# Attention phase: a third stage buffer and a two-window lead for the ScalarE one-hot, with gather indices read straight from the edge-key table

A Trainium2 kernel in raw Bass, reviewed for correctness before it was run.

## The reference

~~~python
import numpy as np
import jax
import jax.numpy as jnp
def _softmax(x, axis=-1):
    return jax.nn.softmax(x, axis=axis)
def _gelu(x):
    return jax.nn.gelu(x, approximate=True)
def _silu(x):
    return jax.nn.silu(x)
def _sigmoid(x):
    return jax.nn.sigmoid(x)
def _layernorm(x, axis=-1, eps=1e-05):
    m = jnp.mean(x, axis=axis, keepdims=True)
    v = jnp.var(x, axis=axis, keepdims=True)
    return (x - m) / jnp.sqrt(v + eps)
def _scatter_add(tgt, idx, src, axis=0):
    return tgt.at[idx].add(src)
def _segment_sum(src, seg, n):
    return jax.ops.segment_sum(src, seg, n)
kernel_name = 'mk_gnn_resnorm_d2_gnn_r32_f4468b'
def setup_inputs(seed: int=0):
    np.random.seed(seed)
    _w = jnp.asarray
    def _rec_inputs():
        import jax
        import jax.numpy as jnp
        _gk = jax.random.key(seed)
        x = -0.000202 + 1 * jax.random.normal(jax.random.fold_in(_gk, 1), (3125, 128), jnp.float32)
        src = jax.random.randint(jax.random.fold_in(_gk, 2), (100000,), 0, 3125, jnp.int32)
        dst = jnp.minimum((3125 * jax.random.uniform(jax.random.fold_in(_gk, 3), (100000,)) ** 2.0).astype(jnp.int32), 99999)
        _o = jnp.argsort(dst, stable=True)
        src = src[_o]
        dst = dst[_o]
        return (x, src, dst)
    x, src, dst = _rec_inputs()
    def _L0_gnn_setup():
        import jax, jax.numpy as jnp
        import numpy as np
        N_NODES = 50000
        N_EDGES = 25000
        IN_FEAT = 128
        UNITS = 128
        EPS = 1e-07
        LEAKY_SLOPE = 0.2
        key = jax.random.key(seed)
        k1, k2, k3, k4 = jax.random.split(key, 4)
        node_states = jax.random.normal(k1, (N_NODES, IN_FEAT), dtype=jnp.float32)
        edges = jax.random.randint(k2, (N_EDGES, 2), 0, N_NODES, dtype=jnp.int64)
        kernel = jax.random.normal(k3, (IN_FEAT, UNITS), dtype=jnp.float32) * 0.05
        kernel_attention = jax.random.normal(k4, (2 * UNITS, 1), dtype=jnp.float32) * 0.05
        return {'node_states': node_states, 'edges': edges, 'kernel': kernel, 'kernel_attention': kernel_attention}
    _L0_gnn_all = _L0_gnn_setup()
    _L0_gnn_in = {k: v for k, v in _L0_gnn_all.items() if k in ('kernel', 'kernel_attention')}
    del _L0_gnn_all
    def _L1_gnn_setup():
        import jax, jax.numpy as jnp
        import numpy as np
        N_NODES = 50000
        N_EDGES = 25000
        NODE_DIM = 128
        HIDDEN = 256
        def _glorot(key, shape):
            fan_in, fan_out = (shape[0], shape[1])
            lim = np.sqrt(6.0 / (fan_in + fan_out)).astype(np.float32)
            return jax.random.uniform(key, shape, jnp.float32, -lim, lim)
        key = jax.random.key(seed)
        ks = jax.random.split(key, 12)
        node_features = jax.random.normal(ks[0], (N_NODES, NODE_DIM), jnp.float32)
        edge_index = jax.random.randint(ks[1], (2, N_EDGES), 0, N_NODES, jnp.int64)
        return {'node_features': node_features, 'edge_index': edge_index, 'Wm1': _glorot(ks[2], (2 * NODE_DIM, HIDDEN)), 'bm1': jnp.zeros((HIDDEN,), jnp.float32), 'Wm2': _glorot(ks[3], (HIDDEN, HIDDEN)), 'bm2': jnp.zeros((HIDDEN,), jnp.float32), 'Wm3': _glorot(ks[4], (HIDDEN, NODE_DIM)), 'bm3': jnp.zeros((NODE_DIM,), jnp.float32), 'Wn1': _glorot(ks[5], (2 * NODE_DIM, HIDDEN)), 'bn1': jnp.zeros((HIDDEN,), jnp.float32), 'Wn2': _glorot(ks[6], (HIDDEN, NODE_DIM)), 'bn2': jnp.zeros((NODE_DIM,), jnp.float32)}
    _L1_gnn_all = _L1_gnn_setup()
    _L1_gnn_in = {k: v for k, v in _L1_gnn_all.items() if k in ('Wm1', 'bm1', 'Wm2', 'bm2', 'Wm3', 'bm3', 'Wn1', 'bn1', 'Wn2', 'bn2')}
    del _L1_gnn_all
    return {'x': x, 'src': src, 'dst': dst, 'L0_gnn_kernel': _L0_gnn_in['kernel'], 'L0_gnn_kernel_attention': _L0_gnn_in['kernel_attention'], 'L1_gnn_Wm1': _L1_gnn_in['Wm1'], 'L1_gnn_bm1': _L1_gnn_in['bm1'], 'L1_gnn_Wm2': _L1_gnn_in['Wm2'], 'L1_gnn_bm2': _L1_gnn_in['bm2'], 'L1_gnn_Wm3': _L1_gnn_in['Wm3'], 'L1_gnn_bm3': _L1_gnn_in['bm3'], 'L1_gnn_Wn1': _L1_gnn_in['Wn1'], 'L1_gnn_bn1': _L1_gnn_in['bn1'], 'L1_gnn_Wn2': _L1_gnn_in['Wn2'], 'L1_gnn_bn2': _L1_gnn_in['bn2']}
def reference(x, src, dst, L0_gnn_kernel, L0_gnn_kernel_attention, L1_gnn_Wm1, L1_gnn_bm1, L1_gnn_Wm2, L1_gnn_bm2, L1_gnn_Wm3, L1_gnn_bm3, L1_gnn_Wn1, L1_gnn_bn1, L1_gnn_Wn2, L1_gnn_bn2):
    import jax
    import jax.numpy as jnp
    def _L0_gnn_ref(node_states, edges, kernel, kernel_attention):
        import jax, jax.numpy as jnp
        import numpy as np
        N_NODES = 50000
        N_EDGES = 25000
        IN_FEAT = 128
        UNITS = 128
        EPS = 1e-07
        LEAKY_SLOPE = 0.2
        n_nodes = node_states.shape[0]
        units = kernel.shape[1]
        h = node_states @ kernel
        edge_states = h[edges].reshape(edges.shape[0], 2 * units)
        scores = jax.nn.leaky_relu(edge_states @ kernel_attention, negative_slope=LEAKY_SLOPE)[:, 0]
        scores_exp = jnp.exp(jnp.clip(scores, -2.0, 2.0))
        tgt = edges[:, 0]
        denom = jax.ops.segment_sum(scores_exp, tgt, num_segments=n_nodes)
        alpha = scores_exp / (denom[tgt] + EPS)
        neigh = h[edges[:, 1]]
        out = jax.ops.segment_sum(neigh * alpha[:, None], tgt, num_segments=n_nodes)
        return out
    def _L1_gnn_ref(node_features, edge_index, Wm1, bm1, Wm2, bm2, Wm3, bm3, Wn1, bn1, Wn2, bn2):
        import jax, jax.numpy as jnp
        import numpy as np
        N_NODES = 50000
        N_EDGES = 25000
        NODE_DIM = 128
        HIDDEN = 256
        def _glorot(key, shape):
            fan_in, fan_out = (shape[0], shape[1])
            lim = np.sqrt(6.0 / (fan_in + fan_out)).astype(np.float32)
            return jax.random.uniform(key, shape, jnp.float32, -lim, lim)
        num_nodes = node_features.shape[0]
        row, col = (edge_index[0], edge_index[1])
        msg_in = jnp.concatenate([node_features[row], node_features[col]], axis=-1)
        h = jax.nn.relu(msg_in @ Wm1 + bm1)
        h = jax.nn.relu(h @ Wm2 + bm2)
        messages = h @ Wm3 + bm3
        agg = jax.ops.segment_sum(messages, col, num_segments=num_nodes)
        count = jax.ops.segment_sum(jnp.ones((messages.shape[0],), messages.dtype), col, num_segments=num_nodes)
        agg = agg / jnp.clip(count, 1.0)[:, None]
        node_in = jnp.concatenate([node_features, agg], axis=-1)
        upd = jax.nn.relu(node_in @ Wn1 + bn1) @ Wn2 + bn2
        return node_features + upd
    edge_index = jnp.stack([src, dst])
    edge_index_t = jnp.stack([src, dst], axis=1)
    x = _layernorm(x + _L0_gnn_ref(x, edge_index_t, L0_gnn_kernel, L0_gnn_kernel_attention), axis=-1)
    x = _layernorm(x + _L1_gnn_ref(x, edge_index, L1_gnn_Wm1, L1_gnn_bm1, L1_gnn_Wm2, L1_gnn_bm2, L1_gnn_Wm3, L1_gnn_bm3, L1_gnn_Wn1, L1_gnn_bn1, L1_gnn_Wn2, L1_gnn_bn2), axis=-1)
    return x
_drawn_inputs = setup_inputs
def setup_inputs(seed=0):
    import zlib
    import numpy as np
    out = dict(_drawn_inputs(seed))
    spreads = {'L1_gnn_bm1': (0.0, 0.788),
     'L1_gnn_bm2': (0.0, 0.356),
     'L1_gnn_bm3': (0.0, 0.312),
     'L1_gnn_bn1': (0.0, 0.1),
     'L1_gnn_bn2': (0.0, 0.1)}
    factors = {}
    for name, (base, spread) in spreads.items():
        noise = np.random.default_rng([zlib.crc32(name.encode()), seed]).standard_normal(out[name].shape)
        drawn = base * np.exp(spread * noise) if base else spread * noise
        out[name] = jnp.asarray(drawn.astype(out[name].dtype))
    for name, factor in factors.items():
        out[name] = (out[name] * factor).astype(out[name].dtype)
    return out
~~~

## The kernel before

This version passed the check below.

Parts that the change does not touch are left out, as marked.

~~~python
import concourse.bass as bass
from concourse import mybir
from contextlib import ExitStack
P = 128
N = 3125
D = 128
H = 256
E = 100000
NBLK, BLK = 25, 125
TILES = 784
QROWS, QTILES = 112, 7
ACT_TILES = 4
REAL_ROWS = E // (QTILES * P)
REST = E - REAL_ROWS * QTILES * P
PAD_DST = N
LOAD_ROWS = ((0, 96), (96, REAL_ROWS))
ROW_PARTS = ((0, 112), (112, BLK))
WIN = 25
SBLK, SW = 5, 625
WM = WIN * SBLK
ROWS_A = 16
NWIN = N // WIN
WPB = BLK // WIN
GATHERED = 2
HEAD = GATHERED + 1
TPT = 2
RING = 4
KEYS = TILES + 6
HEADS = 3
ROWS_AT = HEADS + 1
PACK = 1024
PR = 4
BPT = 4
TURNS_A = (NBLK - 1) // BPT
BANK_BLKS = 3
CH = -(-NBLK // BANK_BLKS)
CUT_CH = 5
PROB_CUT = CUT_CH * BANK_BLKS * BLK
BANKS_AT = (0, 0, 0, 0, 1, 1, 1, 2, 2, 2)
PROB_CUTS = ((0, PROB_CUT), (PROB_CUT, N))
WEIGH_AT = (2, 4)
LEAKY_AT = (3, 4)
SHIFT_AT = 2
EXP_AT = 0
LOW_AT = 1
CAP_AT = 4
GT = 4
GE = GT * P
GROUPS = TILES // GT
GW = 42
GWM = 3 * GW
GUN = 4
NPAD = N + 1 + GW
STEPS = (N + GW) // GW + 1
EPS_ALPHA = 1e-07
EPS_LN = 1e-05
SLOPE = 0.2
CLIP = 2.0
# ... lines 59 to 63 left out
ALU = mybir.AluOpType
ACT = mybir.ActivationFunctionType
AX = mybir.AxisListType
def bounded(value, low, high):
    return value.with_bounds(min_val=low, max_val=high)
class Counted:
    def __init__(self, ctx, nc, name):
        self.sem = ctx.enter_context(nc.semaphore(name))
# ... lines 72 to 76 left out
def index_tables(nc, src, dst, x, w0, att, T, scr_tile, scr_dst, scr_win, scr_pass, scr_eye, table_b):
    with ExitStack() as ctx:
        def sb(name, shape, dt):
            return ctx.enter_context(nc.sbuf_tensor(name, shape, dt))
        EL = QTILES * P
# ... lines 82 to 114 left out
        KB = 3
        psK = [ctx.enter_context(nc.psum_tensor(f"psK{i}", [P, 512], fp32)) for i in range(KB)]
        psT = [ctx.enter_context(nc.psum_tensor(f"psT{i}", [P, 512], fp32)) for i in range(4)]
        keys_read = ctx.enter_context(nc.semaphore("keys_read"))
        w_in = ctx.enter_context(nc.semaphore("w_in"))
        x_in = ctx.enter_context(nc.semaphore("x_in"))
        k_turned = ctx.enter_context(nc.semaphore("k_turned"))
        k_copied = ctx.enter_context(nc.semaphore("k_copied"))
        ka_done = ctx.enter_context(nc.semaphore("ka_done"))
        wk_ready = ctx.enter_context(nc.semaphore("wk_ready"))
        a1b_ready = ctx.enter_context(nc.semaphore("a1b_ready"))
        x_turned = ctx.enter_context(nc.semaphore("x_turned"))
        x_copied = ctx.enter_context(nc.semaphore("x_copied"))
        h_done = ctx.enter_context(nc.semaphore("h_done"))
        h_copied = ctx.enter_context(nc.semaphore("h_copied"))
        s1_done = ctx.enter_context(nc.semaphore("s1_done"))
        s1_copied = ctx.enter_context(nc.semaphore("s1_copied"))
        iota_done = ctx.enter_context(nc.semaphore("iota_done"))
        dst_edges_in = ctx.enter_context(nc.semaphore("dst_edges_in"))
        src_edges_in = ctx.enter_context(nc.semaphore("src_edges_in"))
        padded = ctx.enter_context(nc.semaphore("padded"))
        keys_ready = ctx.enter_context(nc.semaphore("keys_ready"))
        keys_turned = ctx.enter_context(nc.semaphore("keys_turned"))
        tile_range = ctx.enter_context(nc.semaphore("tile_range"))
        range_out = ctx.enter_context(nc.semaphore("range_out"))
        range_back = ctx.enter_context(nc.semaphore("range_back"))
        dst16_ready = ctx.enter_context(nc.semaphore("dst16_ready"))
        dst16_out = ctx.enter_context(nc.semaphore("dst16_out"))
        windows_ready = ctx.enter_context(nc.semaphore("windows_ready"))
        groups_ready = ctx.enter_context(nc.semaphore("groups_ready"))
        windows_out = ctx.enter_context(nc.semaphore("windows_out"))
        tables_out = ctx.enter_context(nc.semaphore("tables_out"))
        tables_back = ctx.enter_context(nc.semaphore("tables_back"))
        passes_done = ctx.enter_context(nc.semaphore("passes_done"))
        step_done = Counted(ctx, nc, "step_done")
        eye_ready = ctx.enter_context(nc.semaphore("eye_ready"))
        eye_out = ctx.enter_context(nc.semaphore("eye_out"))
        zpad_ready = ctx.enter_context(nc.semaphore("zpad_ready"))
        zpad_out = ctx.enter_context(nc.semaphore("zpad_out"))
        block = ctx.enter_context(nc.Block())
        @block.gpsimd
        def _(pool):
# ... lines 157 to 162 left out
            for k in range(SBLK):
                pool.affine_select(out=eye[:, k, :], in_=ones_n[:, :], compare_op=ALU.is_equal, fill=0.0, base=k * BLK,
                                   pattern=[[-1, SW + 1]], channel_multiplier=1).then_inc(eye_ready, 1)
            for out, pattern, base, mult in ((up1[:, :], [[1, TILES]], 1, 0), (down[:, :], [[-1, TILES]], TILES, 0),
                                             (edge[:, :], [[WIN, 2]], 0, WIN),
# ... lines 168 to 177 left out
        def _(sp):
# ... lines 179 to 194 left out
            sp.wait_ge(range_out, 32)
            sp.dma_start(mmb[:, :, :], scr_tile.rearrange("c (o t) -> o c t", o=1).broadcast_to([P, 2, TILES])).then_inc(range_back, 16)
            for c in range(2):
                sp.dma_start(gmm[:, c, :, :], scr_tile[c, :].rearrange("(q r k) -> q r k", r=2, k=GT)).then_inc(range_back, 16)
            sp.wait_ge(eye_ready, 1 + SBLK)
            for a, z in ROW_PARTS:
                sp.dma_start(scr_eye.rearrange("(k p) n -> p k n", p=BLK)[a:z, :, :], eye[a:z, :, :]).then_inc(eye_out, 16)
# ... lines 202 to 211 left out
            sp.wait_ge(windows_out, 16)
            sp.dma_start(T.win_tab[0:1, 0:NWIN], scr_win.rearrange("(o n) -> o n", o=1)).then_inc(tables_back, 16)
            sp.wait_ge(tables_out, 32)
            sp.dma_start(base_all[:, :], scr_pass[1:2, :].broadcast_to([P, GROUPS])).then_inc(tables_back, 16)
# ... lines 216 to 221 left out
        def _(dve):
            def step(ins):
                dve.wait_ge(step_done.sem, step_done.inc(ins))
            dve.memset(e_dst[LOAD_ROWS[1][0]:QROWS, :], PAD_DST).then_inc(padded, 1)
            dve.memset(e_src[LOAD_ROWS[1][0]:QROWS, :], 0).then_inc(padded, 1)
            step(dve.memset(T.edge_keys[:, :, TILES:KEYS], -1.0))
            step(dve.memset(T.row_keys[:, 1, KEYS - 1:KEYS], -1))
            step(dve.memset(T.win_tab[:, NWIN:NWIN + WPB], 0))
            step(dve.memset(T.n_idx[:, TILES:KEYS], 0))
            dve.wait_ge(dst_edges_in, 48)
            step(dve.tensor_copy(keys[:, 3, :], e_dst[:, :]))
            by_tile = keys[:, 3, :].rearrange("q (k p) -> q k p", p=P)
            dve.tensor_reduce(mm[:, 0, :], by_tile, AX.X, ALU.min)
            step(dve.tensor_reduce(mm[:, 1, :], by_tile, AX.X, ALU.max))
            dve.sem_inc(tile_range, 1)
# ... lines 237 to 240 left out
            step(dve.tensor_copy(blkf[:, :], e_blk[:, :]))
            dve.scalar_tensor_tensor(keys[:, 1, :], blkf[:, :], -float(SW), keys[:, 2, :], ALU.mult, ALU.add).then_inc(keys_ready, 1)
            dve.scalar_tensor_tensor(keys[:, 0, :], keys[:, 3, :], float(SBLK), blkf[:, :], ALU.mult, ALU.add).then_inc(keys_ready, 1)
            dve.tensor_copy(dst16[:, :], keys[:, 3, :]).then_inc(dst16_ready, 1)
            dve.wait_ge(iota_done, 6)
# ... lines 246 to 267 left out
                                     psK[k % KB][:, 0:4 * QROWS].rearrange("p (c q) -> p c q", c=4)))
            dve.wait_ge(wk_ready, 2)
            dve.tensor_scalar(a1b[:, :], onesf[:, :], wk[:, D:D + 1], None, ALU.mult).then_inc(a1b_ready, 1)
            dve.wait_ge(keys_read, ACT_TILES)
            step(dve.tensor_copy(T.row_keys[:, 0, :], T.edge_keys[:, 0, :]))
            step(dve.tensor_copy(T.row_keys[:, 1, 0:KEYS - 1], T.edge_keys[:, 0, 1:KEYS]))
            step(dve.tensor_copy(T.n_idx[:, 0:TILES], T.edge_keys[:, 1, 0:TILES]))
            dve.wait_ge(tables_back, 64)
            step(dve.tensor_copy(T.base_i[0:1, :], T.base_row[0:1, :]))
            step(dve.tensor_reduce(T.passes_f[0:1, :], prow[0:1, :], AX.X, ALU.max))
            step(dve.tensor_copy(T.passes_i[0:1, :], T.passes_f[0:1, :]))
            step(dve.tensor_tensor(T.edge_keys[:, 3, 0:TILES].rearrange("p (g k) -> p g k", k=GT),
                                   T.edge_keys[:, 3, 0:TILES].rearrange("p (g k) -> p g k", k=GT),
# ... lines 281 to 316 left out
        def _(act):
            act.wait_ge(k_turned, 1)
            act.activation(wT[:, :], psT[0][:, 0:P], ACT.Copy).then_inc(k_copied, 1)
            act.activation(wk[:, 0:D], w_sb[:, :], ACT.Copy).then_inc(wk_ready, 1)
            for b in range(NBLK):
                act.wait_ge(x_turned, b + 1)
                act.activation(xT[:, b * BLK:(b + 1) * BLK], psT[1 + b % 3][:, 0:BLK], ACT.Copy).then_inc(x_copied, 1)
                if b == 3:
                    act.wait_ge(ka_done, 1)
                    act.activation(wk[:, D:D + 2], psT[0][:, 256:258], ACT.Copy).then_inc(wk_ready, 1)
            for k in range(ACT_TILES):
                act.wait_ge(keys_turned, k + 1)
                act.activation(T.edge_keys[:, :, 0:TILES].rearrange("p c (q k) -> p c q k", k=QTILES)[:, :, :, k],
                               psK[k % KB][:, 0:4 * QROWS].rearrange("p (c q) -> p c q", c=4), ACT.Copy).then_inc(keys_read, 1)
            for b in range(NBLK):
                act.wait_ge(h_done, b + 1)
                act.activation(T.hx[:, b + 1, :], psT[b % 4][0:BLK, 0:D + 2], ACT.Copy).then_inc(h_copied, 1)
            for c in range(7):
                n0, n1 = c * 512, min(N, (c + 1) * 512)
                act.wait_ge(s1_done, c + 1)
                act.activation(T.s1r[:, n0:n1], psT[c % 4][:, 0:n1 - n0], ACT.Copy).then_inc(s1_copied, 1)
            act.activation(T.s2_low[:, :], T.hx[:, 1:NBLK + 1, D + 1], ACT.Copy, bias=CLIP, scale=SLOPE)
            act.activation(T.s2_up[:, :], T.hx[:, 1:NBLK + 1, D + 1], ACT.Copy, bias=CLIP)
            act.activation(T.hx[:, :, D:D + 1], onesf[0:BLK, 0:NBLK + 1].rearrange("p (b o) -> p b o", o=1), ACT.Copy)
def attention(nc, T, scr_eye, wm1, bm1, table_a, table_b):
    with ExitStack() as ctx:
        def sb(name, shape, dt):
            return ctx.enter_context(nc.sbuf_tensor(name, shape, dt))
        def sem(name):
            return ctx.enter_context(nc.semaphore(name))
        W2 = D + 1
        SWE, WME = SW + 1, WM + 1
        HALF = SWE // 2
        xn = T.x1
        hx, s1r = T.hx, T.s1r
        cnt = sb("cnt", [P, 2, N], fp32)
        pr = sb("pr", [BLK, PR, N], fp32)
        acc = sb("acc", [BLK, NBLK, W2], fp32)
        head_m = sb("head_m", [P, HEADS, WME, HEAD], bf16)
        head_n = sb("head_n", [P, HEADS, GATHERED, SWE], bf16)
        third_n = sb("third_n", [P, 2, SWE], bf16)
        apart = sb("apart", [P, SWE], bf16)
        ring_m = sb("ring_m", [P, RING, WME, TPT], bf16)
        ring_n = sb("ring_n", [P, RING, TPT, SWE], bf16)
        block_keys = sb("block_keys", [P, 2, 2 * KEYS], i16)
        row_at = sb("row_at", [P, ROWS_AT, GATHERED], i32)
        caps = sb("caps", [BLK, 2], fp32)
        stage = sb("stage", [P, 2, SWE], fp32)
        psC = [ctx.enter_context(nc.psum_tensor(f"psC{i}", [P, 2, 512], fp32)) for i in range(2)]
        psO = [ctx.enter_context(nc.psum_tensor(f"psO{i}", [P, 512], fp32)) for i in range(2)]
        psX = ctx.enter_context(nc.psum_tensor("psX", [P, 512], fp32))
        psD = ctx.enter_context(nc.psum_tensor("psD", [P, 512], fp32))
        banks = [psO[0], psO[1], psX, psD]
        NB = 3
        PAIRS = -(-NBLK // 2)
        DM = 4
        DCUTS = -(-WIN // DM)
# ... lines 374 to 390 left out
        gathered = [[sem(f"row_in{i}_{k}") for k in range(GATHERED)] for i in range(HEADS)]
        ring_ready = [sem(f"ring_ready{i}") for i in range(TPT)]
        keys_shifted = sem("keys_shifted")
        ring_free = sem("ring_free")
        window_summed = sem("window_summed")
        bank_read = sem("bank_read")
        stage_out = [sem(f"stage_out{i}") for i in range(2)]
        sp_order = sem("sp_order_a")
        pool_order = sem("pool_order_a")
        low_ready = sem("low_ready")
        capped_ready = sem("capped_ready")
        leaky_ready = sem("leaky_ready")
        exp_ready = sem("exp_ready")
# ... lines 404 to 467 left out
                    if u == 3:
                        load(t, v, 4, 5)
                        load(t, v, 5, 7)
            return body
        @block.sync
        def _(sp):
            for s in range(2):
                sp.sem_inc(stage_out[s], 32)
            def body(t, v):
                for u in range(WPB):
                    w = (v + 1) * WPB + u
                    if u == 0:
                        sp.wait_ge(prob_ready, (t * BPT + v + 2) * 2)
                        sp.sem_inc(sp_order, 1)
                    sp.wait_ge(bank_read, t * (BPT * WPB) + w + 3)
                    sp.sem_inc(sp_order, 1)
                    sp.dma_start(cnt[u * WIN:u * WIN + ROWS_A, (v + 1) % 2, :], stage[0:ROWS_A * SBLK, w % 2, 0:SW]).then_inc(stage_out[w % 2], 16)
                    sp.dma_start(cnt[u * WIN + ROWS_A:(u + 1) * WIN, (v + 1) % 2, :], stage[ROWS_A * SBLK:WM, w % 2, 0:SW]).then_inc(stage_out[w % 2], 16)
            blocks(sp, body)
            sp.wait_ge(prob_ready, 4 + 2 * (NBLK - 1))
            sp.dma_start(w.rearrange("p (c h) -> p c h", c=2), wm1.rearrange("(c f) h -> f c h", c=2)).then_inc(loaded, 16)
            sp.dma_start(b1, bm1.rearrange("(o h) -> o h", o=1).broadcast_to([P, H])).then_inc(loaded, 16)
            for g in range(PAIRS):
                blks = pair(g)
# ... lines 492 to 504 left out
        def _(pool):
# ... lines 506 to 511 left out
            def pick():
# ... lines 513 to 515 left out
                pool.affine_select(out=mask[:, :], in_=mask[:, :], compare_op=ALU.is_ge, fill=0.0, base=0,
                                   pattern=[[-SBLK, WIN]], channel_multiplier=1).then_inc(mask_ready, 1)
                pool.wait_ge(mask_ready, 3)
                pool.affine_select(out=mask[:, :], in_=mask[:, :], compare_op=ALU.is_ge, fill=0.0, base=SBLK - 1,
                                   pattern=[[SBLK, WIN]], channel_multiplier=-1).then_inc(mask_ready, 1)
            regs = [pool.alloc_register(f"pool_win{i}") for i in range(WPB)]
            def rows_of(w, u):
                first = pool.snap(pool.snap(regs[u % WPB], min_val=0, max_val=PACK * TILES) >> 10, min_val=0, max_val=TILES - 1)
                pool.tensor_copy(row_at[:, w % ROWS_AT, :], T.n_idx[:, bass.ds(first, GATHERED)]).then_inc(row_ready, 1)
            pool.reg_load(regs[0:1], T.win_tab[0:1, 0:1])
            rows_of(0, 0)
            def body(t, v):
                made = t * (BPT * WPB) + (v + 1) * WPB + 1
                pool.reg_load(regs[1:WPB], T.win_tab[0:1, bass.ds(made, WPB - 1)])
                pool.reg_load(regs[0:1], T.win_tab[0:1, bass.ds(made + WPB - 1, 1)])
                for u in range(WPB):
                    w = (v + 1) * WPB + u
                    pool.wait_ge(row_ready, t * (BPT * WPB) + w + 1)
                    pool.wait_ge(head_free, t * (BPT * WPB) + w + 1)
                    pool.sem_inc(pool_order, 1)
                    for s in range(GATHERED):
                        pool.indirect_dma_start(head_n[:, w % HEADS, s, :], None, scr_eye,
                                                bass.IndirectOffsetOnAxis(ap=row_at[:, w % ROWS_AT, s:s + 1], axis=0)).then_inc(gathered[w % HEADS][s], 16)
                    rows_of(w + 1, u + 1)
                    if v == -1 and u == 1:
# ... lines 541 to 546 left out
            pool.tensor_tensor(spread, node_inv[:, :].rearrange("p (o w) -> p o w", o=1).broadcast_to([WIN, WIN, NWIN]),
                               T.ident[0:WIN, 0:WIN].rearrange("p (m o) -> p m o", o=1).broadcast_to([WIN, WIN, NWIN]), ALU.mult).then_inc(spread_ready, 1)
            for g in range(PAIRS):
                s, i = g % NB, len(pair(g))
# ... lines 551 to 553 left out
        def _(pe):
# ... lines 555 to 558 left out
            def sum_chunk(t, v, c):
                n = (v // 2) * CH + c
                if c in (0, CUT_CH):
                    pe.wait_ge(prob_ready, (t * BPT + 2 * (v // 2)) * 2 + (5 if c == 0 else 6))
                pe.wait_ge(chunk_added, t * (2 * CH) + n + (1 if t == 0 else 1 + len(banks) - 2))
                bank = banks[n % len(banks)] if t == 0 else psO[n % 2]
# ... lines 565 to 569 left out
                last.then_inc(chunk_done, 1)
            def head(t, v, u, first):
                w = (v + 1) * WPB + u
                bank = psC[w % 2]
                for c in chunks_at(v, u):
                    sum_chunk(t, v, c)
                pe.wait_ge(bank_read, t * (BPT * WPB) + w + 1)
                pe.wait_ge(head_ready, t * (BPT * WPB) + w + 1)
                for s in range(GATHERED):
                    pe.wait_ge(gathered[w % HEADS][s], 16 * (w // HEADS) + 16)
                    for k in range(2):
                        last = pe.matmul(bank[0:WME, k, 0:HALF], head_m[:, w % HEADS, :, s], head_n[:, w % HEADS, s, k * HALF:(k + 1) * HALF],
# ... lines 582 to 590 left out
                                         start=False, stop=True, skip_group_check=True)
                last.then_inc(ring_free, 1)
            def after(t, v, u):
                w = (v + 1) * WPB + u
                pe.wait_ge(third_ready, t * (BPT * WPB) + w + 2)
                for k in range(2):
                    last = pe.matmul(psC[w % 2][0:WME, k, 0:HALF], head_m[:, w % HEADS, :, GATHERED], third_n[:, w % 2, k * HALF:(k + 1) * HALF],
                                     start=False, stop=True, skip_group_check=True)
                last.then_inc(window_summed, 1)
            blocks(pe, windows(pe, "pe", head, tile, after))
            pe.wait_ge(mask_ready, 4)
            pe.wait_ge(bank_read, NWIN + 2)
            pe.wait_ge(chunk_added, 2 * TURNS_A * CH + len(banks))
            pe.matmul(psD[0:WIN, 0:NWIN], mask[0:WM, :], T.edges_of[0:WM, :], start=True, stop=True).then_inc(nodes_summed, 1)
            for c in range(2):
                sum_chunk(TURNS_A, 0, c)
# ... lines 607 to 632 left out
                              start=True, stop=True).then_inc(edges_summed, 1)
        @block.scalar
        def _(act):
            act.sem_inc(bank_read, 2)
            regs = [act.alloc_register(f"act_win{i}") for i in range(WPB)]
            def apart_of(u, made):
                third = act.snap(act.snap(regs[u % WPB], min_val=0, max_val=PACK * TILES) >> 10, min_val=0, max_val=TILES - 1) + GATHERED
                act.wait_ge(third_ready, made + 1)
                act.activation(apart[:, :], T.iota_n[:, :], ACT.Square, bias=T.edge_keys[:, 1, bass.ds(third, 1)], scale=-1.0).then_inc(apart_ready, 1)
            def third_hot(w, made):
                act.wait_ge(apart_ready, made + 1)
                act.activation(third_n[:, w % 2, :], apart[:, :], ACT.Relu, bias=1.0, scale=-1.0).then_inc(third_ready, 1)
            def exp(b):
                slot = pr[:, (b + 1) % PR, :]
                act.wait_ge(capped_ready, b + 1)
                act.activation(slot, slot, ACT.Exp, bias=caps[:, 1:2], scale=-1.0).then_inc(exp_ready, 1)
            act.reg_load(regs[0:1], T.win_tab[0:1, 0:1])
            act.sem_inc(third_ready, 1)
            apart_of(0, 0)
            third_hot(0, 0)
            def body(t, v):
                slot = pr[:, (v + 2) % PR, :]
                b = t * BPT + v + 1
                made = t * (BPT * WPB) + (v + 1) * WPB + 1
                act.reg_load(regs[1:WPB], T.win_tab[0:1, bass.ds(made, WPB - 1)])
                act.reg_load(regs[0:1], T.win_tab[0:1, bass.ds(made + WPB - 1, 1)])
                for u in range(WPB):
                    w = (v + 1) * WPB + u
                    apart_of(u + 1, made + u)
                    act.wait_ge(window_summed, t * (BPT * WPB) + w + 1 + HEADS)
                    act.wait_ge(stage_out[w % 2], t * (BPT * WPB * 16) + 32 * (w // 2) + 32)
                    act.activation(stage[0:WME, w % 2, :].rearrange("p (k n) -> p k n", k=2), psC[w % 2][0:WME, :, 0:HALF], ACT.Copy,
                                   accum_out=T.edges_of[0:WME, bass.ds(t * (BPT * WPB) + w, 1)]).then_inc(bank_read, 1)
                    third_hot(w + 1, made + u)
                    if u == EXP_AT and v >= 0:
                        exp(v)
                    if u == LOW_AT:
                        if v >= 0:
                            act.wait_ge(chunk_done, t * (2 * CH) + (v // 2) * CH + CH)
                        else:
                            act.wait_ge(caps_ready, 2)
                        act.activation(slot, s1r[0:BLK, :], ACT.Relu, bias=T.s2_low[:, bass.ds(b, 1)], scale=SLOPE).then_inc(low_ready, 1)
                    if u == CAP_AT:
                        act.wait_ge(leaky_ready, (t * BPT + v + 2) * 2)
                        act.activation(slot, slot, ACT.Relu, bias=caps[:, 0:1], scale=-1.0).then_inc(capped_ready, 1)
            blocks(act, body)
            exp(NBLK - 1)
            for c in range(CH + 3):
                if 2 <= c <= DCUTS + 1:
                    a, z = some_nodes(c - 2)
                    act.wait_ge(edges_summed, c - 1)
                    act.activation(T.inv.rearrange("p (w m) -> p m w", m=WIN)[:, a:z, :],
                                   psD[:, 0:(z - a) * NWIN].rearrange("p (m w) -> p m w", w=NWIN), ACT.Copy).then_inc(edges_read, 1)
                for g in pairs_of(c - 3):
                    s, i = g % NB, len(pair(g))
                    act.wait_ge(rest_ready[1], g + 1)
                    act.activation(b_st[:, s, 0:i, 2, :], rest[:, s, 0:i, :], ACT.Copy).then_inc(part_ready[2], 1)
                if c < CH:
                    bs = slice(chunk(c)[0], chunk(c)[-1] + 1)
                    act.wait_ge(var_ready, c + 1)
                    act.activation(T.std[:, bs], T.den[:, bs], ACT.Sqrt).then_inc(std_ready, 1)
                if 1 <= c <= CH:
                    a, z = chunk(c - 1)[0] * BLK, (chunk(c - 1)[-1] + 1) * BLK
                    act.wait_ge(x_turned, c)
                    act.activation(T.x1T[:, a:z], psX[:, 0:z - a], ACT.Copy).then_inc(x_copied, 1)
                for g in pairs_of(c - 2):
                    s, i = g % NB, len(pair(g))
                    act.wait_ge(rest_ready[0], g + 1)
                    act.activation(b_st[:, s, 0:i, 1, :], rest[:, s, 0:i, :], ACT.Copy).then_inc(part_ready[1], 1)
                for g in pairs_of(c - 1):
                    s, i = g % NB, len(pair(g))
                    act.wait_ge(ab_done, g + 1)
                    if g >= NB:
                        act.wait_ge(b_out[s], 32 * (g // NB))
                    act.activation(b_st[:, s, 0:i, 0, :], psC[g % 2][0:BLK, 1, 0:i * H].rearrange("p (b h) -> p b h", h=H), ACT.Copy).then_inc(part_ready[0], 1)
        @block.vector
        def _(dve):
# ... lines 710 to 723 left out
            def leaky(t, v, part):
                cols = slice(*PROB_CUTS[part])
                slot = pr[:, (v + 2) % PR, cols]
                if part == 0:
                    dve.wait_ge(low_ready, t * BPT + v + 2)
                dve.scalar_tensor_tensor(slot, s1r[0:BLK, cols], T.s2_up[:, bass.ds(t * BPT + v + 1, 1)], slot, ALU.add, ALU.max).then_inc(leaky_ready, 1)
            def weigh(t, v, part):
                slot = pr[:, (v + 1) % PR, slice(*PROB_CUTS[part])]
                if part == 0:
                    for s in range(2):
                        stored = ((v + 1) * WPB - 1 - s) // 2 + 1
                        dve.wait_ge(stage_out[s], t * (BPT * WPB * 16) + 32 * stored + 32)
                    dve.wait_ge(exp_ready, t * BPT + v + 1)
                dve.tensor_tensor(slot, slot, cnt[0:BLK, v % 2, slice(*PROB_CUTS[part])], ALU.mult).then_inc(prob_ready, 1)
            def shift_keys(v):
                dve.tensor_scalar(block_keys[:, (v + 2) % 2, :], block_keys[:, (v + 1) % 2, :], -float(WM * WPB), None, ALU.add).then_inc(keys_shifted, 1)
            def hot_rows(at, n, v, u, tiles):
                keys = block_keys[:, (v + 1) % 2, bass.ds(n + (n & 1) * (KEYS - 1), tiles)].rearrange("p (o s) -> p o s", o=1)
                iota = T.iota_m if tiles == TPT else T.iota_h
                return dve.tensor_tensor(at, iota[:, u, :, :], keys.broadcast_to([P, WME, tiles]), ALU.is_equal)
            def head(t, v, u, first):
                w = (v + 1) * WPB + u
                if u == 0:
                    dve.wait_ge(keys_shifted, t * BPT + v + 2)
                dve.wait_ge(window_summed, t * (BPT * WPB) + w + 1)
                hot_rows(head_m[:, w % HEADS, :, :], first, v, u, HEAD).then_inc(head_ready, 1)
            def tile(n, now, slot, t, v, u):
                dve.wait_ge(ring_free, now)
                hot_rows(ring_m[:, bass.ds(slot, 1), :, :].rearrange("p o m s -> p (o m) s"), n, v, u, TPT)
                for s in range(TPT):
                    dve.tensor_scalar(ring_n[:, bass.ds(slot, 1), s, :].rearrange("p o n -> p (o n)"), T.iota_n[:, :],
                                      T.edge_keys[:, 1, bass.ds(n + s, 1)], None, ALU.is_equal).then_inc(ring_ready[s], 1)
            def after(t, v, u):
                if v >= 0 and u in WEIGH_AT:
# ... lines 758 to 768 left out
            dve.wait_ge(nodes_summed, 1)
            dve.tensor_scalar(node_has[:, :], psD[0:WIN, 0:NWIN], 1.0, None, ALU.min).then_inc(spread_ready, 1)
            dve.tensor_scalar(node_inv[:, :], psD[0:WIN, 0:NWIN], 1.0, None, ALU.max).then_inc(spread_ready, 1)
            dve.wait_ge(spread_ready, 2)
            dve.reciprocal(node_inv[:, :], node_inv[:, :]).then_inc(spread_ready, 1)
# ... lines 774 to 802 left out
            def tables(g):
# ... lines 804 to 810 left out
                if g >= NB:
                    dve.wait_ge(part_ready[2], g - NB + 1)
                dve.tensor_tensor(rest[:, s, 0:i, :], psC[g % 2][0:BLK, 1, 0:i * H].rearrange("p (b h) -> p b h", h=H), b_st[:, s, 0:i, 0, :], ALU.subtract).then_inc(rest_ready[0], 1)
            for c in range(CH + 2):
                if c < CH:
# ... lines 816 to 820 left out
class Update:
    CB = 4
    def __init__(self, nc, ctx, T, out, ps1, ps2, psA):
        def sb(name, shape, dt):
            return ctx.enter_context(nc.sbuf_tensor(name, shape, dt))
        def sem(name):
            return ctx.enter_context(nc.semaphore(name))
        self.T, self.out = T, out
        self.cuts = [(a * BLK, min(NBLK, a + self.CB) * BLK) for a in range(0, NBLK, self.CB)]
        CW = self.CB * BLK
# ... lines 831 to 850 left out
    def sync(self, sp):
        T = self.T
# ... lines 853 to 858 left out
    def tensor(self, pe):
        T, cuts, psM, psU, psV, msg, u1 = self.T, self.cuts, self.psM, self.psU, self.psV, self.msg, self.u1
        CUTS = len(cuts)
# ... lines 862 to 889 left out
    def scalar(self, act):
        T, cuts = self.T, self.cuts
        CUTS = len(cuts)
# ... lines 893 to 905 left out
    def vector(self, dve):
        T, cuts, psM, psV = self.T, self.cuts, self.psM, self.psV
        CUTS = len(cuts)
# ... lines 909 to 954 left out
def messages(nc, T, wm2, bm2, table_a, table_b, scr_dst, bm3, wm3, bn1, wn1, wn2, bn2, out):
    with ExitStack() as ctx:
        def sb(name, shape, dt):
            return ctx.enter_context(nc.sbuf_tensor(name, shape, dt))
        def sem(name):
            return ctx.enter_context(nc.semaphore(name))
        BR = 65
# ... lines 962 to 980 left out
        ps1 = [[ctx.enter_context(nc.psum_tensor(f"ps1_{i}{k}", [P, GE], fp32)) for k in range(2)] for i in range(2)]
        ps2 = [ctx.enter_context(nc.psum_tensor(f"ps2_{i}", [P, 2, H], fp32)) for i in range(2)]
        psA = [ctx.enter_context(nc.psum_tensor(f"psA_{i}", [P, 512], fp32)) for i in range(2)]
# ... lines 984 to 1012 left out
        LAST = GROUPS - GUN
# ... lines 1014 to 1140 left out
        def _(act):
# ... lines 1142 to 1150 left out
            def part1(n, u, q):
                act.wait_ge(h2_summed, (n + u) * 2 + q + 5)
                act.activation(h2[0][:, u % 2, 2 * q:2 * q + 2, :], ps2[q][:, :, :], ACT.Relu).then_inc(part1_ready, 1)
            def part2(n, u, q):
                act.wait_ge(rest_ready, (n + u) * 2 + q + 3)
                act.activation(h2[1][:, u % 2, 2 * q:2 * q + 2, :], rest1[:, u % 2, 2 * q:2 * q + 2, :], ACT.Copy).then_inc(part2_ready, 1)
            def start(n):
                for u in range(GUN):
                    act.activation(idx[:, u, :], T.edge_keys[:, 2, u * GT:(u + 1) * GT], ACT.Copy).then_inc(idx_ready, 1)
                high(n, 0)
            agg_flat = T.agg[:, :, :].rearrange("p k n -> p (k n)")
            act.activation(agg_flat, T.ident[:, 0:1].broadcast_to([P, 2 * NPAD]), ACT.Copy, scale=0.0).then_inc(agg_cleared, 1)
            def body(n, i, first, last):
                for u in range(GUN):
                    act.wait_ge(agg_summed, n + u + 1)
# ... lines 1166 to 1178 left out
        def _(dve):
# ... lines 1180 to 1185 left out
            dve.tensor_copy(w_hi[:, :, :], w[:, :, :]).then_inc(split_done, 1)
            dve.tensor_scalar(third[:, :], third_i[:, :], 21846.0, None, ALU.mult).then_inc(setup_done, 1)
            dve.wait_ge(split_done, 1)
            dve.tensor_tensor(w_lo[:, :, :], w[:, :, :], w_hi[:, :, :].bitcast(fp32), ALU.subtract).then_inc(split_done, 1)
# ... lines 1190 to 1195 left out
            dve.wait_ge(setup_done, 2)
            dve.tensor_copy(third_i[:, :], third[:, :]).then_inc(setup_done, 1)
            dve.wait_ge(setup_done, 3)
            dve.tensor_single_scalar(third_i[:, :], third_i[:, :], 16, ALU.logical_shift_right).then_inc(setup_done, 1)
            dve.wait_ge(setup_done, 4)
            dve.tensor_copy(third[:, :], third_i[:, :]).then_inc(setup_done, 1)
            dve.wait_ge(setup_done, 5)
            dve.sem_inc(lo_ready, 4)
# ... lines 1204 to 1228 left out
            def start(n):
                one_hots(n, 0, 0)
                one_hots(n, 0, 1)
                low(n, 0)
            def body(n, i, first, last):
                if not first:
                    dve.reg_mov(before, regs[GUN - 1])
# ... lines 1236 to 1259 left out
            def end(p):
                dve.wait_ge(agg_added, (p + 1) * GROUPS + 2)
                dve.tensor_scalar(T.edge_keys[:, 3, 0:TILES], T.edge_keys[:, 3, 0:TILES], -float(GW), None, ALU.add).then_inc(sweep_done, 1)
                dve.tensor_scalar(T.neg_base[:, :], T.neg_base[:, :], -float(GW), None, ALU.add).then_inc(sweep_done, 1)
                dve.tensor_scalar(T.base_row[:, :], T.base_row[:, :], float(GW), float(N + 1), ALU.add, ALU.min).then_inc(sweep_done, 1)
# ... lines 1265 to 1274 left out
def gnn_kernel(nc, x, src, dst, w0, att, wm1, bm1, wm2, bm2, wm3, bm3, wn1, bn1, wn2, bn2, out):
    def dram(name, shape, dt):
        return nc.dram_tensor(name, shape, dt, kind="Internal").ap()
# ... lines 1278 to 1284 left out
    with ExitStack() as ctx:
        def sb(name, shape, dt):
            return ctx.enter_context(nc.sbuf_tensor(name, shape, dt))
        T = Tables()
# ... lines 1289 to 1305 left out
        T.inv = T.hx_inv[:, 0:N]
        with ExitStack() as early:
            def sb_early(name, shape, dt):
                return early.enter_context(nc.sbuf_tensor(name, shape, dt))
            T.iota_m = sb_early("iota_m", [P, WPB, WM + 1, TPT], i16)
            T.iota_h = sb_early("iota_h", [P, WPB, WM + 1, HEAD], i16)
            T.n_idx = sb_early("n_idx", [P, KEYS], i32)
            T.row_keys = sb_early("row_keys", [P, 2, KEYS], i16)
            T.hx = T.hx_inv[0:BLK, N - (NBLK - 1) * (D + 2):N + 2 * (D + 2)].rearrange("p (b w) -> p b w", w=D + 2)
            T.s1r = T.x1T
            T.s2_low = sb_early("s2_low", [BLK, NBLK], fp32)
            T.s2_up = sb_early("s2_up", [BLK, NBLK], fp32)
            index_tables(nc, src, dst, x, w0, att, T, scr_tile, scr_dst, scr_win, scr_pass, scr_eye, table_b)
# ... lines 1319 to 1327 left out
_INS = ["x", "src", "dst", "L0_gnn_kernel", "L0_gnn_kernel_attention", "L1_gnn_Wm1", "L1_gnn_bm1", "L1_gnn_Wm2",
        "L1_gnn_bm2", "L1_gnn_Wm3", "L1_gnn_bm3", "L1_gnn_Wn1", "L1_gnn_bn1", "L1_gnn_Wn2", "L1_gnn_bn2"]
def kernel(**inputs):
# ... lines 1331 to 1336 left out
    for name in _INS:
        a = np.ascontiguousarray(inputs[name])
        arrays[f"in_{name}"] = a
        args.append(nc.dram_tensor(f"in_{name}", a.shape, mb.dt.from_np(a.dtype), kind="ExternalInput").ap())
    out = nc.dram_tensor("out_0", (N, D), mb.dt.float32, kind="ExternalOutput").ap()
# ... lines 1342 to 1344 left out
~~~

## The change

The change loosens the coupling between ScalarE, TensorE and the SP copies in the attention pass. Window counts now leave PSUM through three `stage` buffers instead of two. The third head tile's one-hot is built two windows ahead into a `third_n` ring of `HEADS` slots. To pay for the space, the int32 copy `n_idx` is dropped, and GpSimd converts the row numbers directly from `T.edge_keys`, whose padding in that row becomes 0.

~~~diff
--- before.py
+++ after.py
@@ -26,8 +26,9 @@
 TPT = 2
 RING = 4
 KEYS = TILES + 6
 HEADS = 3
+STAGES = 3
 ROWS_AT = HEADS + 1
 PACK = 1024
 PR = 4
 BPT = 4
@@ -226,9 +227,9 @@
             dve.memset(e_src[LOAD_ROWS[1][0]:QROWS, :], 0).then_inc(padded, 1)
             step(dve.memset(T.edge_keys[:, :, TILES:KEYS], -1.0))
             step(dve.memset(T.row_keys[:, 1, KEYS - 1:KEYS], -1))
             step(dve.memset(T.win_tab[:, NWIN:NWIN + WPB], 0))
-            step(dve.memset(T.n_idx[:, TILES:KEYS], 0))
+            step(dve.memset(T.edge_keys[:, 1, TILES:KEYS], 0.0))
             dve.wait_ge(dst_edges_in, 48)
             step(dve.tensor_copy(keys[:, 3, :], e_dst[:, :]))
             by_tile = keys[:, 3, :].rearrange("q (k p) -> q k p", p=P)
             dve.tensor_reduce(mm[:, 0, :], by_tile, AX.X, ALU.min)
@@ -270,9 +271,8 @@
             dve.tensor_scalar(a1b[:, :], onesf[:, :], wk[:, D:D + 1], None, ALU.mult).then_inc(a1b_ready, 1)
             dve.wait_ge(keys_read, ACT_TILES)
             step(dve.tensor_copy(T.row_keys[:, 0, :], T.edge_keys[:, 0, :]))
             step(dve.tensor_copy(T.row_keys[:, 1, 0:KEYS - 1], T.edge_keys[:, 0, 1:KEYS]))
-            step(dve.tensor_copy(T.n_idx[:, 0:TILES], T.edge_keys[:, 1, 0:TILES]))
             dve.wait_ge(tables_back, 64)
             step(dve.tensor_copy(T.base_i[0:1, :], T.base_row[0:1, :]))
             step(dve.tensor_reduce(T.passes_f[0:1, :], prow[0:1, :], AX.X, ALU.max))
             step(dve.tensor_copy(T.passes_i[0:1, :], T.passes_f[0:1, :]))
@@ -353,16 +353,16 @@
         pr = sb("pr", [BLK, PR, N], fp32)
         acc = sb("acc", [BLK, NBLK, W2], fp32)
         head_m = sb("head_m", [P, HEADS, WME, HEAD], bf16)
         head_n = sb("head_n", [P, HEADS, GATHERED, SWE], bf16)
-        third_n = sb("third_n", [P, 2, SWE], bf16)
+        third_n = sb("third_n", [P, HEADS, SWE], bf16)
         apart = sb("apart", [P, SWE], bf16)
         ring_m = sb("ring_m", [P, RING, WME, TPT], bf16)
         ring_n = sb("ring_n", [P, RING, TPT, SWE], bf16)
         block_keys = sb("block_keys", [P, 2, 2 * KEYS], i16)
         row_at = sb("row_at", [P, ROWS_AT, GATHERED], i32)
         caps = sb("caps", [BLK, 2], fp32)
-        stage = sb("stage", [P, 2, SWE], fp32)
+        stage = sb("stage", [P, STAGES, SWE], fp32)
         psC = [ctx.enter_context(nc.psum_tensor(f"psC{i}", [P, 2, 512], fp32)) for i in range(2)]
         psO = [ctx.enter_context(nc.psum_tensor(f"psO{i}", [P, 512], fp32)) for i in range(2)]
         psX = ctx.enter_context(nc.psum_tensor("psX", [P, 512], fp32))
         psD = ctx.enter_context(nc.psum_tensor("psD", [P, 512], fp32))
@@ -393,9 +393,9 @@
         keys_shifted = sem("keys_shifted")
         ring_free = sem("ring_free")
         window_summed = sem("window_summed")
         bank_read = sem("bank_read")
-        stage_out = [sem(f"stage_out{i}") for i in range(2)]
+        stage_out = [sem(f"stage_out{i}") for i in range(STAGES)]
         sp_order = sem("sp_order_a")
         pool_order = sem("pool_order_a")
         low_ready = sem("low_ready")
         capped_ready = sem("capped_ready")
@@ -470,9 +470,9 @@
                         load(t, v, 5, 7)
             return body
         @block.sync
         def _(sp):
-            for s in range(2):
+            for s in range(STAGES):
                 sp.sem_inc(stage_out[s], 32)
             def body(t, v):
                 for u in range(WPB):
                     w = (v + 1) * WPB + u
@@ -480,10 +480,10 @@
                         sp.wait_ge(prob_ready, (t * BPT + v + 2) * 2)
                         sp.sem_inc(sp_order, 1)
                     sp.wait_ge(bank_read, t * (BPT * WPB) + w + 3)
                     sp.sem_inc(sp_order, 1)
-                    sp.dma_start(cnt[u * WIN:u * WIN + ROWS_A, (v + 1) % 2, :], stage[0:ROWS_A * SBLK, w % 2, 0:SW]).then_inc(stage_out[w % 2], 16)
-                    sp.dma_start(cnt[u * WIN + ROWS_A:(u + 1) * WIN, (v + 1) % 2, :], stage[ROWS_A * SBLK:WM, w % 2, 0:SW]).then_inc(stage_out[w % 2], 16)
+                    sp.dma_start(cnt[u * WIN:u * WIN + ROWS_A, (v + 1) % 2, :], stage[0:ROWS_A * SBLK, w % STAGES, 0:SW]).then_inc(stage_out[w % STAGES], 16)
+                    sp.dma_start(cnt[u * WIN + ROWS_A:(u + 1) * WIN, (v + 1) % 2, :], stage[ROWS_A * SBLK:WM, w % STAGES, 0:SW]).then_inc(stage_out[w % STAGES], 16)
             blocks(sp, body)
             sp.wait_ge(prob_ready, 4 + 2 * (NBLK - 1))
             sp.dma_start(w.rearrange("p (c h) -> p c h", c=2), wm1.rearrange("(c f) h -> f c h", c=2)).then_inc(loaded, 16)
             sp.dma_start(b1, bm1.rearrange("(o h) -> o h", o=1).broadcast_to([P, H])).then_inc(loaded, 16)
@@ -520,9 +520,9 @@
                                    pattern=[[SBLK, WIN]], channel_multiplier=-1).then_inc(mask_ready, 1)
             regs = [pool.alloc_register(f"pool_win{i}") for i in range(WPB)]
             def rows_of(w, u):
                 first = pool.snap(pool.snap(regs[u % WPB], min_val=0, max_val=PACK * TILES) >> 10, min_val=0, max_val=TILES - 1)
-                pool.tensor_copy(row_at[:, w % ROWS_AT, :], T.n_idx[:, bass.ds(first, GATHERED)]).then_inc(row_ready, 1)
+                pool.tensor_copy(row_at[:, w % ROWS_AT, :], T.edge_keys[:, 1, bass.ds(first, GATHERED)]).then_inc(row_ready, 1)
             pool.reg_load(regs[0:1], T.win_tab[0:1, 0:1])
             rows_of(0, 0)
             def body(t, v):
                 made = t * (BPT * WPB) + (v + 1) * WPB + 1
@@ -593,9 +593,9 @@
             def after(t, v, u):
                 w = (v + 1) * WPB + u
                 pe.wait_ge(third_ready, t * (BPT * WPB) + w + 2)
                 for k in range(2):
-                    last = pe.matmul(psC[w % 2][0:WME, k, 0:HALF], head_m[:, w % HEADS, :, GATHERED], third_n[:, w % 2, k * HALF:(k + 1) * HALF],
+                    last = pe.matmul(psC[w % 2][0:WME, k, 0:HALF], head_m[:, w % HEADS, :, GATHERED], third_n[:, w % HEADS, k * HALF:(k + 1) * HALF],
                                      start=False, stop=True, skip_group_check=True)
                 last.then_inc(window_summed, 1)
             blocks(pe, windows(pe, "pe", head, tile, after))
             pe.wait_ge(mask_ready, 4)
@@ -635,36 +635,36 @@
         def _(act):
             act.sem_inc(bank_read, 2)
             regs = [act.alloc_register(f"act_win{i}") for i in range(WPB)]
             def apart_of(u, made):
-                third = act.snap(act.snap(regs[u % WPB], min_val=0, max_val=PACK * TILES) >> 10, min_val=0, max_val=TILES - 1) + GATHERED
+                third = act.snap(act.snap(regs[u], min_val=0, max_val=PACK * TILES) >> 10, min_val=0, max_val=TILES - 1) + GATHERED
                 act.wait_ge(third_ready, made + 1)
                 act.activation(apart[:, :], T.iota_n[:, :], ACT.Square, bias=T.edge_keys[:, 1, bass.ds(third, 1)], scale=-1.0).then_inc(apart_ready, 1)
             def third_hot(w, made):
                 act.wait_ge(apart_ready, made + 1)
-                act.activation(third_n[:, w % 2, :], apart[:, :], ACT.Relu, bias=1.0, scale=-1.0).then_inc(third_ready, 1)
+                act.activation(third_n[:, w % HEADS, :], apart[:, :], ACT.Relu, bias=1.0, scale=-1.0).then_inc(third_ready, 1)
             def exp(b):
                 slot = pr[:, (b + 1) % PR, :]
                 act.wait_ge(capped_ready, b + 1)
                 act.activation(slot, slot, ACT.Exp, bias=caps[:, 1:2], scale=-1.0).then_inc(exp_ready, 1)
-            act.reg_load(regs[0:1], T.win_tab[0:1, 0:1])
+            act.reg_load(regs[0:2], T.win_tab[0:1, 0:2])
             act.sem_inc(third_ready, 1)
-            apart_of(0, 0)
-            third_hot(0, 0)
+            for w in range(2):
+                apart_of(w, w)
+                third_hot(w, w)
             def body(t, v):
                 slot = pr[:, (v + 2) % PR, :]
                 b = t * BPT + v + 1
-                made = t * (BPT * WPB) + (v + 1) * WPB + 1
-                act.reg_load(regs[1:WPB], T.win_tab[0:1, bass.ds(made, WPB - 1)])
-                act.reg_load(regs[0:1], T.win_tab[0:1, bass.ds(made + WPB - 1, 1)])
+                made = (v + 1) * WPB + 2
+                act.reg_load(regs, T.win_tab[0:1, bass.ds(made, WPB)])
                 for u in range(WPB):
                     w = (v + 1) * WPB + u
-                    apart_of(u + 1, made + u)
+                    apart_of(u, made + u)
                     act.wait_ge(window_summed, t * (BPT * WPB) + w + 1 + HEADS)
-                    act.wait_ge(stage_out[w % 2], t * (BPT * WPB * 16) + 32 * (w // 2) + 32)
-                    act.activation(stage[0:WME, w % 2, :].rearrange("p (k n) -> p k n", k=2), psC[w % 2][0:WME, :, 0:HALF], ACT.Copy,
+                    act.wait_ge(stage_out[w % STAGES], 32 * (w // STAGES) + 32)
+                    act.activation(stage[0:WME, w % STAGES, :].rearrange("p (k n) -> p k n", k=2), psC[w % 2][0:WME, :, 0:HALF], ACT.Copy,
                                    accum_out=T.edges_of[0:WME, bass.ds(t * (BPT * WPB) + w, 1)]).then_inc(bank_read, 1)
-                    third_hot(w + 1, made + u)
+                    third_hot(w + 2, made + u)
                     if u == EXP_AT and v >= 0:
                         exp(v)
                     if u == LOW_AT:
                         if v >= 0:
@@ -729,11 +729,11 @@
                 dve.scalar_tensor_tensor(slot, s1r[0:BLK, cols], T.s2_up[:, bass.ds(t * BPT + v + 1, 1)], slot, ALU.add, ALU.max).then_inc(leaky_ready, 1)
             def weigh(t, v, part):
                 slot = pr[:, (v + 1) % PR, slice(*PROB_CUTS[part])]
                 if part == 0:
-                    for s in range(2):
-                        stored = ((v + 1) * WPB - 1 - s) // 2 + 1
-                        dve.wait_ge(stage_out[s], t * (BPT * WPB * 16) + 32 * stored + 32)
+                    for s in range(STAGES):
+                        stored = ((t * BPT + v + 1) * WPB - 1 - s) // STAGES + 1
+                        dve.wait_ge(stage_out[s], 32 * stored + 32)
                     dve.wait_ge(exp_ready, t * BPT + v + 1)
                 dve.tensor_tensor(slot, slot, cnt[0:BLK, v % 2, slice(*PROB_CUTS[part])], ALU.mult).then_inc(prob_ready, 1)
             def shift_keys(v):
                 dve.tensor_scalar(block_keys[:, (v + 2) % 2, :], block_keys[:, (v + 1) % 2, :], -float(WM * WPB), None, ALU.add).then_inc(keys_shifted, 1)
@@ -1308,9 +1308,8 @@
             def sb_early(name, shape, dt):
                 return early.enter_context(nc.sbuf_tensor(name, shape, dt))
             T.iota_m = sb_early("iota_m", [P, WPB, WM + 1, TPT], i16)
             T.iota_h = sb_early("iota_h", [P, WPB, WM + 1, HEAD], i16)
-            T.n_idx = sb_early("n_idx", [P, KEYS], i32)
             T.row_keys = sb_early("row_keys", [P, 2, KEYS], i16)
             T.hx = T.hx_inv[0:BLK, N - (NBLK - 1) * (D + 2):N + 2 * (D + 2)].rearrange("p (b w) -> p b w", w=D + 2)
             T.s1r = T.x1T
             T.s2_low = sb_early("s2_low", [BLK, NBLK], fp32)
~~~

## The check

The check is the build for the chip, then a run in the instruction-level simulator with its race detector on. The run must end, and the outputs must be finite and agree with the reference within bounds. The ways it can end:

A. it passes
B. a data race: two accesses to the same memory (SBUF, PSUM or DRAM) that nothing orders, a PSUM bank conflict among them
C. a semaphore race: a wait that different increments can meet, or an increment or clear that is not ordered with a wait and can change what the wait sees
D. deadlock or hang: instructions wait on each other for ever, whether the build finds the cycle, the simulator stops, or the run times out
E. NaN or inf turns up in an output or on the way
F. wrong values: finite, but they differ from the reference by more than the check allows
G. a read of memory that was never written or still holds another tile's data, or an access out of bounds
H. the build refuses the kernel: no space, an operand or instruction that the hardware rules do not allow, or a check of the builder such as low-precision accumulation
I. the chip stops the program with an error

## The review, before the run

**Trip structure.** The main blocks must run unrolled with `t = 0` and `v` from -1 to 23. The unchanged wait `gathered[w % HEADS][s], 16 * (w // HEADS) + 16` carries no `t`. With 20 windows per turn, a modulus of 3 would not survive a restart of `w`. `if t == 0` in `sum_chunk` agrees with this reading. So `w` is global, 0 to 124, and dropping `t` from ScalarE's stage wait and from `made` is sound. `stored` keeps `t * BPT`, so it is also right for a tail call with `t = TURNS_A, v = 0`.

**`stage` / `stage_out`.** ScalarE writes slot `w % 3` after `32 * (w // STAGES) + 32`. That is the initial 32 plus 32 for each of the `w // 3` earlier users, so all of them have landed. SP reads after `bank_read >= w + 3`, which is two credits plus `w + 1` copies. The pair for `w + 3` is issued only after ScalarE has waited for the pair of `w`. Each semaphore therefore has one pair in flight, and no partial count can stand in for another.

**`weigh`.** With M = (v+1)*5, the count per residue is (M-1-s)//3+1. For M = 5 that gives 2, 2, 1. For M = 125 it gives 42, 42, 41, which sums to 125. All of the block's copies into `cnt` are covered. Reuse of `cnt` still hangs on `prob_ready`.

**`third_n`.** `third_hot(w + 2)` writes slot (w+2)%3, last read by window w-1. ScalarE has just waited `window_summed >= w + 1 + HEADS`, so window w is summed. TensorE waits `third_ready >= w + 2`. That is the initial 1 plus hots 0 to w, so it cannot read early. Both sides index by `w % HEADS`.

**`apart`.** It is a single buffer. `apart_of` for window w+2 waits for `third_ready` w+3, exactly the count after hot w+1. `third_hot` waits for `apart_ready` w+3. The prologue (0, then 1) fits the same counts, and nothing waits on a later event.

**PSUM.** `psC[w % 2]` is still guarded by `bank_read >= w + 1` before the head matmuls. The earlier one-hots do not bypass that wait.

**Registers.** `made = (v + 1) * WPB + 2` with `regs[u]` gives window w+2. The last load reads columns 122 to 126. Columns 125 to 129 were set by the `win_tab` memset, so the extra windows have first tile 0. The final hot, 126, writes slot 0, whose last reader was window 123, already summed. Loading five registers in one `reg_load` is new; the visible loads took at most four.

**Edge keys.** Row 1's padding is cleared after the -1 memset, both under `step`, and the transposed writes touch only columns 0 to TILES. A tile start of at most 783 reaches column 785 of 790, so both the gather and the third tile stay in bounds. The padding now matches column 0 in the n one-hot. The m key there is still -1 and only moves down, so the product is zero. The fp32 values are exact integers, already used in `is_equal`, so GpSimd's conversion to int32 gives the old indices. ScalarE and VectorE wrote this table in the earlier block, and both engines already read it across that block boundary.

**Semaphore and step counts.** One more semaphore is allocated. `step_done` is counted automatically, and the removed copy ordered nothing else that is visible.

**Space.** `third_n` grows by 1252 bytes per partition and `stage` by 2504, while `n_idx` frees 3160. The net growth in attention is 596 bytes. The visible attention tensors come to about 128.6 KB. My estimate of the surviving tables adds about 65 KB, below the roughly 208 KiB the Trainium skill's SBUF page gives as usable on trn2. Some allocations are not shown.

**Least trusted.** The SBUF budget and the five-register load, both questions for the build. After those comes any overlay on `stage` in the unseen lines.

A 82%, B 4%, C 2%, D 2%, E 1%, F 2%, G 2%, H 5%, I 0%

Forecast: A

## The result

The version passed the check. It also gave the right result on a Trainium2 chip.

## An earlier try

An earlier version of this change failed with a data race:

~~~text
RaceCondition: Single-core race (core 0)
READ(cnt) without proper synchronization with prior op WRITE(cnt) that updates stage_out2 to 1328, but this READ only waited on stage_out2 >= 1312. The prior op is SDMA packets on HWDGE queue of SP (qSPDynamicHW) engines 0,1,2,3,4,5,6,7,8,9,10,11,12,13,14,15 (#270 on engine 0).
Prior Instruction I-1046 :  SP DMACopy out=[dt.float32@cnt_set+312500:[[6250, 16], [625, 5], [1, 625]]] in=[dt.float32@stage_set+1252:[[1878, 80], [1, 1], [1, 625]]] queue=qSPDynamicHW mode=Copy oob_is_err=True cce_op=AluOpType.bypass single_packet=False ant_dge_precooked=False  update:S[stage_out2]+=16
Current Instruction I-26669 : DVE TensorTensor wait:S[exp_ready]>=25 out=[dt.float32@pr_set+3125:[[12500, 125], [1, 1875]]] in=[dt.float32@pr_set+3125:[[12500, 125], [1, 1875]], dt.float32@cnt_set:[[6250, 125], [1, 1875]]] op=AluOpType.mult  update:S[prob_ready]++1
~~~

From that version to this one:

~~~diff
--- before.py
+++ after.py
@@ -725,19 +725,19 @@
                 cols = slice(*PROB_CUTS[part])
                 slot = pr[:, (v + 2) % PR, cols]
                 if part == 0:
                     dve.wait_ge(low_ready, t * BPT + v + 2)
                 dve.scalar_tensor_tensor(slot, s1r[0:BLK, cols], T.s2_up[:, bass.ds(t * BPT + v + 1, 1)], slot, ALU.add, ALU.max).then_inc(leaky_ready, 1)
             def weigh(t, v, part):
                 slot = pr[:, (v + 1) % PR, slice(*PROB_CUTS[part])]
                 if part == 0:
                     for s in range(STAGES):
-                        stored = ((v + 1) * WPB - 1 - s) // STAGES + 1
+                        stored = ((t * BPT + v + 1) * WPB - 1 - s) // STAGES + 1
                         dve.wait_ge(stage_out[s], 32 * stored + 32)
                     dve.wait_ge(exp_ready, t * BPT + v + 1)
                 dve.tensor_tensor(slot, slot, cnt[0:BLK, v % 2, slice(*PROB_CUTS[part])], ALU.mult).then_inc(prob_ready, 1)
             def shift_keys(v):
                 dve.tensor_scalar(block_keys[:, (v + 2) % 2, :], block_keys[:, (v + 1) % 2, :], -float(WM * WPB), None, ALU.add).then_inc(keys_shifted, 1)
             def hot_rows(at, n, v, u, tiles):
                 keys = block_keys[:, (v + 1) % 2, bass.ds(n + (n & 1) * (KEYS - 1), tiles)].rearrange("p (o s) -> p o s", o=1)
                 iota = T.iota_m if tiles == TPT else T.iota_h
                 return dve.tensor_tensor(at, iota[:, u, :, :], keys.broadcast_to([P, WME, tiles]), ALU.is_equal)
~~~

## Which parts matter

Each of these was run through the same check:

- the change without its part at lines 397 to 485 (from `stage_out = [sem(f"stage_out{i}") for i in range(2)]`) of the kernel before: was refused by the build ("IndexError: list index out of range /   line 634, in attention: @block.scalar /   line 678, in _: blocks(act, body)")
- the change without its part at lines 656 to 1312 (from `made = t * (BPT * WPB) + (v + 1) * WPB + 1`) of the kernel before: was refused by the build ("IndexError: list index out of range /   line 679, in _: blocks(act, body) /   line 440, in blocks: body(0, v)")

## Why

**Stage count in `weigh`.** This is the place where an earlier try failed. With two slots, a turn of `BPT * WPB` = 20 windows adds 10 pairs per slot, so `t * (BPT * WPB * 16)` was an exact 320 per turn. Twenty windows do not divide by three, so the turn has to go inside the floor division.

The earlier try left it out there, with `stored = ((v + 1) * WPB - 1 - s) // STAGES + 1`. That works while `t` is 0. The last `weigh` waits for `exp_ready` >= 25, which is `t = 6, v = 0`. There the old line gave stored = 2, 2, 1, hence waits of 96, 96 and 64, all passed long before.

VectorE's strongest wait on slot 2 was still the one from M = 120: stored 40, 32*40 + 32 = 1312. ScalarE's wait before it fills slot 2 for window 122 is 1312 too, so the 1312 in the race report fits both. The writer it names brings `stage_out2` to 1328. Its `cnt` offset 312500 is partition 50, so u = 2, and its `stage` offset 1252 is slot 2; this is the first copy of window 122.

The present line, `((t * BPT + v + 1) * WPB - 1 - s) // STAGES + 1`, takes M = 125 and gives 42, 42, 41. The waits become 1376, 1376 and 1344, which cover all 125 pairs. `exp_ready` alone cannot stand in: through ScalarE's own stage waits it follows the copies up to window 121, but not those of windows 122 to 124.

**Which `t` the loop uses.** ScalarE's `act.wait_ge(stage_out[w % STAGES], 32 * (w // STAGES) + 32)` and its `made` carry no `t`. They hold because the blocks run with `t = 0`. The traceback of one left-out run shows `body(0, v)`, and the 1312 above agrees with it.

**Reuse of `stage`.** ScalarE fills the slot of window w+3 only after both copies of window w have landed. SP issues the pair of w+3 only after that fill. One pair per semaphore is in flight, so a later copy's increments cannot complete an earlier count.

**`third_n` and `apart`.** The hot for w+2 follows `window_summed >= w + 1 + HEADS`, so window w-1, the last reader of that slot, is done. TensorE waits `third_ready >= w + 2`, the credit plus hots 0 to w. Writer and reader both use `w % HEADS`; a `% 2` left on one side would pair a window with another window's one-hot (not run). By the counts, two slots would also be ordered, since window w itself is summed by then (not run). `apart` for w+2 waits `third_ready >= w + 3`, the count after hot w+1.

**Edge-key padding.** Row 1 is set by `dve.memset(T.edge_keys[:, 1, TILES:KEYS], 0.0)`. A window whose first tile is 783 gathers column 784, so a padding of -1 would reach the indirect DMA as a row index (not run). The block boundary orders the GpSimd read.

**Over-reach at the end.** The last load reads `win_tab` columns 122 to 126, and columns 125 to 129 are memset.

**Left-out runs.** Both stopped in the build with `IndexError`: `stage_out` of two entries indexed with 2, and `apart_of(u + 1, ...)` reaching `regs[5]` once the `% WPB` was gone. They show only that these parts belong together, nothing about ordering.

Not settled: the starting credit on `window_summed` is inferred from its waits, and the gain in time is not shown.

## On a chip

This version also gave the right result on a Trainium2 chip, so no value error is left open for that run. DMA completion times can vary between runs, and the Trainium skill's page "DMA: Bandwidth & Descriptors" says only a full semaphore count means that the data has landed. For the copies from `stage` into `cnt`, repeated safety therefore rests on the counted `stage_out` waits in the code, not on one good run.

## The review in hindsight

The forecast was right. The step that decided it is this one: "`stored` keeps `t * BPT`, so it is also right for a tail call with `t = TURNS_A, v = 0`", followed by the count for M = 125, "42, 42, 41, which sums to 125". The earlier try lacked exactly that term and raced exactly there.

The inference that the blocks run with `t = 0`, drawn from `gathered[w % HEADS][s], 16 * (w // HEADS) + 16`, was also sound and is borne out by `body(0, v)`.

One weakness is real. The review named the SBUF budget and the five-register load as least trusted, and did not list the tail, which it had checked rightly in half a sentence and one count. The mixed forms in the change pointed to the tail: ScalarE's stage wait drops `t`, while VectorE's `stored` keeps it inside the floor. Working out what the tail would wait for without that term (96, 96, 64) would have shown how much hangs on it.

## What to carry to other kernels

When the number of slots in a ring with one semaphore per slot changes, check whether the new number divides the trips of a turn; if not, a linear term per turn is no longer exact in the wait on a slot's semaphore, and wherever the turn index can differ from 0 the turn must go inside the floor division. Count the waits also for calls outside the loop, where the turn index takes another value: the race reported for the earlier try sat in the tail, behind waits that had passed long before. Check that the waits on the path of a consumer fed by DMA cover every copy it reads, as the three full `stage_out` counts do in `weigh` here, since a compute engine's semaphore does not by itself cover copies still in flight.
